# A change to a kernel

A Trainium2 kernel in raw Bass. Each change is traced through the code before it is run; then its result is given, and at the end why.

## The inputs

From the reference program:

~~~python
kernel_name = 'mk_xattn_ffn_d1_seqx_r4_fa3e8d'
~~~

The reference program's inputs, by name, type and shape:

~~~text
x: float32 [8, 256, 512]
fside_S2_0: float32 [256]
ctx_2048: float32 [8, 256, 512]
L0_xattn_k: float32 [32, 512]
L0_ffn_gate_w: float32 [8, 512]
L0_ffn_shared_wg: float32 [704, 512]
L0_ffn_shared_wu: float32 [704, 512]
L0_ffn_shared_wd: float32 [512, 704]
L0_ffn_exp_wg: float32 [8, 352, 512]
L0_ffn_exp_wu: float32 [8, 352, 512]
L0_ffn_exp_wd: float32 [8, 512, 352]
~~~

## The kernel

This version passes the check below. Parts that the changes do not touch are left out, as marked.

~~~python
from contextlib import ExitStack
import concourse.bass as bass
from concourse import mybir
ALU = mybir.AluOpType
ACT = mybir.ActivationFunctionType
AX_X = mybir.AxisListType.X
F32 = mybir.dt.float32
F16 = mybir.dt.float16
I32 = mybir.dt.int32
U32 = mybir.dt.uint32
P = 128
B, S, L = 8, 256, 512
NH = 8
H = S // NH
LB = L // P
HG = 8
G = H // HG
RG = HG * NH
TG = B * RG
Q = TG // P
T = B * S
COLS = B * NH * NH
E = 8
FF = 352
FK = -(-FF // P)
SFF = 704
SM = -(-SFF // P)
HALF = SFF % P
SH_GU = LB * 2 * SFF
SH_W = SH_GU + SM * L
SH_PIECE = 1024
SH_PIECES = -(-SH_W // SH_PIECE)
EX_W = 2 * LB * FF + FK * L
EX_PARTS = 4
EX_PIECE = EX_W // EX_PARTS
TILES = 2 * T // P + E - 1
TURNED_LAST = 2
EROWS = T + P
TROWS = E * EROWS + P
ROW_W = 2 * L + 16
SLOT = slice(L, L + 2)
RING = 4
FRONT = 2 * RING
EPS = 1e-5
ROUTE_SCALE = 2.5
WS = 256.0
SLOTS = -(-TILES // RING) * RING
CONST_W = 4 * P + 20 + SLOTS + Q + 1
KREV = L + P
SPLITS = 3
DVE_LOWS = (0, 1, 3, 5, 6, 7, 8, 9, 11) + tuple(range(2 * HG - 2, H, 2))
DOWN_AT = SM
WARM = 20
def xattn_moe(nc, x, ctx, ctx_hidden, skip, krev, gate_w, shared_w, expert_w, consts, table0, zeros, out):
    split_filters = nc.dram_tensor("split_filters", [H, 2 * KREV], F16).ap()
# ... lines 56 to 60 left out
    pair_words = nc.dram_tensor("pair_rows", [TROWS, ROW_W // 2], I32).ap()
    pair_rows = pair_words.bitcast(F16)
    with ExitStack() as stack:
        def sb(name, shape, dt):
            return stack.enter_context(nc.sbuf_tensor(name, shape, dt))
        def sem(name):
            return stack.enter_context(nc.semaphore(name))
        ps = stack.enter_context(nc.psum_tensor("banks", [P, 8, 512], F32))
        arena = sb("arena", [P, E * EX_W], F32)
        place = [0]
        def carve(words):
            place[0] += words
            return arena[:, place[0] - words:place[0]]
# ... lines 74 to 91 left out
        experts = arena[:, :].bitcast(F16)
        x_tok = [sb(f"x_tok{i}", [P, Q, L], F32) for i in range(2)] + [x_tok2]
        normed_rows = sb("normed", [P, Q * ROW_W // 2], F32)
        normed = normed_rows[:, 0:Q * L].rearrange("p (q l) -> p q l", q=Q)
# ... lines 96 to 104 left out
        stage = [stages[:, 0:EX_PIECE], stages[:, EX_PIECE:2 * EX_PIECE],
                 x_tok[1].rearrange("p q l -> p (q l)")[:, 0:EX_PIECE], mixT[:, 0:EX_PIECE]]
        early = {1: 3 * EX_W, 2: 4 * EX_W, 4: 5 * EX_W}
        pool_expert = 2
        pool_parts = (0, 1)
        def raw_piece(e, c):
            if e in early:
                return arena[:, early[e] + c * EX_PIECE:early[e] + (c + 1) * EX_PIECE]
            return stage[c]
        def high_done(e, c):
            return SH_PIECES + e * EX_PARTS + c + 1
        def low_count(e):
            return EX_PARTS * (e + 1) - (len(pool_parts) if e >= pool_expert else 0)
# ... lines 118 to 122 left out
        ident, block8, before, ones = (con[:, i * P:(i + 1) * P] for i in range(4))
# ... lines 124 to 183 left out
        by_token, by_hidden = ([t[:, EX_PIECE + i * FK * P:EX_PIECE + (i + 1) * FK * P].bitcast(F16) for i in range(2)]
                               for t in (x_tok[1].rearrange("p q l -> p (q l)"), mixT))
        whole = (FK - 1) * P
        hm_tail = slice(FK * P - FF + whole, FK * P)
# ... lines 188 to 228 left out
        mix_done = sem("mix_done")
        v_ready = sem("v_ready")
        skip_ready = sem("skip_ready")
        tokT_ready = sem("tokT_ready")
        tokT_done = sem("tokT_done")
# ... lines 234 to 277 left out
        bank = [ps[:, i, :] for i in range(8)]
        GATE, UP = bank[4], bank[5]
# ... lines 280 to 305 left out
        def turn_bank(name, g, k):
            n = sum(len(list(turns_of(*w))) for w in turn_order[:turn_order.index((name, g))])
            return bank[6 + (n + k) % 2]
        first_bank = bank[4:4 + Q]
        turned_bank = bank[5]
        def tile_bank(slot, half):
            return bank[2 * (slot % 2) + half][:, 0:FF]
        def out_bank(t):
            return bank[4 + (2 + t % 2 if isinstance(t, int) and t >= TILES - TURNED_LAST else 0)]
        def first_rows(half, b2):
            q = slice(2 * half, 2 * half + 2)
            return (x_tok[0][b2 * RG:(b2 + 1) * RG, q, :],
                    x_rows[0].rearrange("(q t) r l -> t r q l", t=2)[b2][:, q, :])
        def backward(raw, parts):
            return bass.AP(raw.tensor, raw.offset + L - 1, [raw.ap[0], [L, parts], [-1, L]])
        def toeplitz(s, part, d):
            return filt[s % 2][:, part * L + d * P:part * L + (d + 1) * P]
        def low_done(s, n=LB - 1):
            on_dve = sum(1 for i in DVE_LOWS if i <= s)
            if s in DVE_LOWS:
                return kvl_by_dve, on_dve + Q - 1
            return kvl_by_pool, LB * (s - on_dve) + n + 1
        def by_tile(v, q):
            c = COLS // Q
            return v.rearrange("p (a t) -> p a t", t=COLS)[:, :, q * c:(q + 1) * c]
        def heads(v):
            return v.rearrange("p (a r) -> p a r", r=RG)
        def gate_up_part(t, at, m):
            dims = [[2 * SFF, LB], [SFF - HALF, 1 if half_tile(m) else 2], [1, P]]
            return bass.AP(t.tensor, t.offset + at + m * P, [t.ap[0]] + dims)
        def shared_width(i):
            return LB * P if i == 0 else SH_PIECE
        def shared_loads(i):
            return 3 if i == DOWN_AT else 2 if 0 < i < DOWN_AT else 1
        def shared_raw(i):
            return shared_stage[i][:, 0:shared_width(i)]
        def as_piece(raw, i):
            return raw if i >= DOWN_AT else raw.rearrange("p (a h c) -> p a h c", a=LB, c=P)
        def shared_piece(i, down, gate_up):
            if i >= DOWN_AT:
                return down[:, (i - DOWN_AT) * SH_PIECE:(i - DOWN_AT + 1) * SH_PIECE]
            return gate_up_part(gate_up, 0, i)
        def down_bank(g, q):
            return bank[q] if g == G - 2 else bank[4 + (q if g == G - 1 else q % 2)]
        def half_tile(m):
            return isinstance(m, int) and m == 0
# ... lines 352 to 356 left out
        def _(sp):
            def load_filter(s):
                sp.wait_ge(filt_ready, s)
                sp.dma_start(filt_raw.rearrange("p (t l) -> p t l", t=2), filters[s]).then_inc(filt_in, 16)
            def load_rows(dst, src, done):
                for b2 in range(2):
                    sp.dma_start(dst[b2 * RG:(b2 + 1) * RG, :, :],
                                 src.rearrange("(q t) r l -> t r q l", t=2)[b2]).then_inc(done, 16)
            def load_context(g):
                sp.wait_ge(skip_done, Q * g)
                load_rows(ctx_tok, ctx_rows[g], ctx_in[g])
            def load_hidden(g):
                sp.dma_start(cT[g % 2], ctx_hidden[g]).then_inc(cT_in[g], 16)
            def store(dst, src, done):
                for b2 in range(2):
                    sp.dma_start(dst.rearrange("(q t) r l -> t r q l", t=2)[b2],
                                 src[b2 * RG:(b2 + 1) * RG, :, :]).then_inc(done, 16)
# ... lines 374 to 389 left out
            def load_piece(e, c):
                done = early_in[e][c] if e in early else stage_in[c]
                sp.dma_start(raw_piece(e, c), expert_w[bass.ds(e, 1), :, c * EX_PIECE:(c + 1) * EX_PIECE]
                             .rearrange("e p n -> (e p) n")).then_inc(done, 16)
            def load_expert(e, *parts):
                for c in parts or range(EX_PARTS):
                    if e not in early:
                        sp.wait_ge(piece_l, low_count(0 if e == 3 else 3 if e == 5 else e - 1) - EX_PARTS + c + 1)
                    load_piece(e, c)
            def turn_rows(g):
                if g > 0:
                    sp.wait_ge(gu_ready, SM * g)
                for q in range(Q):
                    sp.wait_ge(xf_low, Q * g + q + 1)
                    sp.dma_start(xf[:, :, :, q * P:(q + 1) * P].rearrange("p t a c -> p (t a) c"),
                                 kept[g][:, q, 0:2 * L], transpose=True).then_inc(xf_in, 16)
# ... lines 406 to 417 left out
            load_filter(1)
            load_rows(x_tok[1], x_rows[1], x_in[1])
            sp.dma_start(pair_words[E * EROWS:TROWS, SLOT], table0[0:P, :]).then_inc(init_done, 16)
            sp.dma_start(pair_rows[E * EROWS:TROWS, 0:2 * L], zeros.bitcast(F16)).then_inc(init_done, 16)
# ... lines 422 to 442 left out
            for g in range(1, G):
# ... lines 444 to 452 left out
                if g >= 2:
                    sp.wait_ge(base_ready, Q * (g - 1))
                    store(out_rows[g - 2], x_tok[(g - 2) % 3], base_stored)
                if 1 < g < G - 1:
                    load_context(g + 1)
                load_filter(s0 + 4)
                if g == 1:
                    sp.wait_ge(shared_l, 7)
                    load_rows(x_tok[2], x_rows[2], x_in[2])
                elif g == 2:
                    sp.wait_ge(base_stored, 32)
                    load_rows(x_tok[0], x_rows[3], x_in[3])
                for h in range(5, HG + 2):
                    if s0 + h < H:
# ... lines 467 to 480 left out
            sp.wait_ge(base_ready, Q * (G - 1))
            store(out_rows[G - 2], x_tok[(G - 2) % 3], base_stored)
            load_expert(3)
            sp.wait_ge(base_stored, 32 * (G - 1))
# ... lines 485 to 493 left out
            def row_of(t):
                return sp.value_load(tile_row[0:1, bass.ds(t, 1)], min_val=0, max_val=TROWS - P)
            def load_tile(t, slot):
                sp.dma_start(xg[slot], pair_rows[bass.ds(row_of(t), P), 0:2 * L], transpose=True
                             ).then_inc(rows_in[slot], 16)
            def load_ids(t, slot):
                sp.dma_start(ids[slot][:], pair_words[bass.ds(row_of(t), P), SLOT]).then_inc(ids_in[slot], 16)
# ... lines 501 to 510 left out
            def turn_hidden(t, slot):
                if not isinstance(t, int) or t >= 2:
                    sp.wait_ge(r_down, t - 1)
                    if not isinstance(t, int):
                        sp.sem_inc(sp_passed, 1)
                sp.wait_ge(r_hl, t + 1)
                if not isinstance(t, int):
                    sp.sem_inc(sp_passed, 1)
                sp.dma_start(by_hidden[slot].rearrange("p (a t) -> p a t", t=P), by_token[slot], transpose=True
                             ).then_inc(hidden_in[slot], 16)
            for t in range(FRONT):
# ... lines 522 to 524 left out
                if t == 1:
                    load_expert(6, 3)
                    sp.wait_ge(base_ready, Q * G)
                    store(out_rows[G - 1], x_tok[(G - 1) % 3], base_stored)
                elif t >= RING:
                    sp.wait_ge(added[t % 2], 16 * (t // 2 - 1))
# ... lines 531 to 573 left out
            def second_outer(q):
                pool.wait_ge(tokT_done, q + 1)
                pairs_of = B // Q
                to = by_tile(kv[1], q).rearrange("p a (b j i) -> p a b j i", i=NH, j=NH)
                shape = [P, LB, NH, NH]
                for b in range(pairs_of):
                    a = slice(pairs_of * q + b, None, B)
                    v, c = (heads(t)[:, a, NH:2 * NH] for t in (vT[0], cT[0]))
                    last = nc.gpsimd.tensor_tensor(to[:, :, b], v[:, :, None, :].to_broadcast(shape),
                                                   c[:, :, :, None].to_broadcast(shape), ALU.mult)
                last.then_inc(kv_ready, 1)
            def first_inverse_root(half):
                q = slice(2 * half, 2 * half + 2)
                pool.wait_ge(first_var, half + 1)
                nc.gpsimd.tensor_tensor(rstd[:, q], var_eps[:, q], minus_half[:, q], ALU.pow).then_inc(first_rstd, 1)
            def low_parts(s):
                if s not in DVE_LOWS:
                    pool.wait_ge(kvh_ready, s + Q)
                    for lb in range(LB):
                        c = slice(lb * COLS, (lb + 1) * COLS)
                        nc.gpsimd.tensor_tensor(kvl[s % SPLITS][:, c], kv[s % 2][:, c], kvh[s % SPLITS][:, c],
                                                ALU.subtract).then_inc(kvl_by_pool, 1)
            def inverse_root(n):
                pool.wait_ge(var_ready, n)
                nc.gpsimd.tensor_tensor(rstd[:], var_eps[:], minus_half[:], ALU.pow).then_inc(rstd_ready, 1)
            def place(q, k):
                return bass.IndirectOffsetOnAxis(ap=row[:, q, k:k + 1], axis=0)
# ... lines 601 to 613 left out
            def piece(i):
                pool.wait_ge(piece_h, i + 1)
                nc.gpsimd.tensor_tensor(shared_piece(i, d_l, gu_l), as_piece(shared_raw(i), i),
                                        shared_piece(i, d_h, gu_h), ALU.subtract).then_inc(shared_l, 1)
            def expert_low(e, c):
                pool.wait_ge(piece_h, high_done(e, c))
                at, raw = e * (2 * EX_W) + c * EX_PIECE, raw_piece(e, c)
                for i in range(2):
                    w = slice(i * EX_PIECE // 2, (i + 1) * EX_PIECE // 2)
                    last = nc.gpsimd.tensor_tensor(experts[:, at + EX_W:at + EX_W + EX_PIECE][:, w], raw[:, w],
                                                   experts[:, at:at + EX_PIECE][:, w], ALU.subtract)
                last.then_inc(piece_l_pool, 1)
# ... lines 626 to 677 left out
            def before_of(t):
                return pool.value_load(tile_prev[0:1, bass.ds(t, 1)], min_val=16, max_val=16 * TILES)
# ... lines 680 to 692 left out
        def _(pe):
            turn = [0]
            def take():
                k = turn[0]
                turn[0] += 1
                if k >= 2:
                    pe.wait_ge(*turn_read[k - 2])
                return bank[6 + k % 2]
            def split_products(dst, w, x, n, first=0, end=None):
                for k in range(first, end or n):
                    (wh, wl), (xh, xl) = w(k), x(k)
                    nc.tensor.matmul(dst, wh, xh, start=(k == 0), stop=False)
                    nc.tensor.matmul(dst, wh, xl, start=False, stop=False)
                    last = nc.tensor.matmul(dst, wl, xh, start=False, stop=(k == n - 1))
                return last
# ... lines 708 to 720 left out
            def transpose_tile(dst, src, done):
                for lb in range(LB):
                    last = nc.tensor.transpose(dst[:, lb * P:(lb + 1) * P], src(lb), ident)
                last.then_inc(done, 1)
            def prepare(g, tiles=range(Q)):
                for q in tiles:
                    t = take()
                    pe.wait_ge(v_ready, Q * g + q + 1)
                    transpose_tile(t, lambda lb: normed[:, q, lb * P:(lb + 1) * P], tokT_ready)
            def skip_sum(g, q):
                t = take()
                pe.wait_ge(skip_ready, Q * g + q + 1)
                nc.tensor.matmul(t, block8, skipped[q % 2][:], start=True, stop=True).then_inc(skipsum_ready, 1)
            def mix_out(g, tiles=range(Q)):
                pe.wait_ge(mix_done, HG * (g + 1))
                for q in tiles:
                    transpose_tile(take(), lambda lb: mixT[:, lb * TG + q * P:lb * TG + (q + 1) * P], outT_ready)
            def logits(g):
                turn[0] += Q
                t = take()
                pe.wait_ge(xf_in, 16 * Q * (g + 1))
                pe.wait_ge(gate_split_l, 1)
                for q in range(Q):
                    last = split_products(
                        t[:, q * E:(q + 1) * E],
                        lambda lb: (xfh[:, lb, q * P:(q + 1) * P], xfl[:, lb, q * P:(q + 1) * P]),
                        lambda lb: (gate_h[:, lb * E:(lb + 1) * E], gate_l[:, lb * E:(lb + 1) * E]), LB)
                last.then_inc(logit_ready, 1)
            def ranks(g):
                t = take()
                pe.wait_ge(picked_ready, g + 1)
                nc.tensor.matmul(t[:, 0:(Q + 1) * E], before16, picked[:].rearrange("p q e -> p (q e)"), start=True, stop=False)
                for k in range(Q):
                    last = nc.tensor.matmul(t[:, (k + 1) * E:(Q + 1) * E].rearrange("p (q e) -> p q e", e=E), ones16,
                                            picked[:, k:k + 1, :].to_broadcast([P, Q - k, E]), start=False,
                                            stop=(k == Q - 1))
                last.then_inc(rank_ready, 1)
# ... lines 758 to 766 left out
                    def weights(lb):
                        c = bass.ds(lb * 2 * SFF + half * (SFF - HALF) + m * P, P)
                        return gu_h[:, c], gu_l[:, c]
# ... lines 770 to 772 left out
            def down_products(g, q, first=0, end=SM):
                dst, c = down_bank(g, q), slice(q * P, (q + 1) * P)
                for k in range(first, end):
                    w = slice(k * L, (k + 1) * L)
                    nc.tensor.matmul(dst, hTh[:, k, c], d_h[:, w], start=(k == 0), stop=False)
                    if half_tile(k):
                        last = nc.tensor.matmul(dst, hTh[0:HALF, k, c], d_l[0:HALF, w], start=False, stop=False)
                    else:
                        nc.tensor.matmul(dst, hTl[:, k, c], d_h[:, w], start=False, stop=False)
                        last = nc.tensor.matmul(dst, hTh[:, k, c], d_l[:, w], start=False, stop=(k == SM - 1))
                return last
# ... lines 784 to 811 left out
            for q in range(Q):
                pe.wait_ge(v_ready, q + 1)
                transpose_tile(first_bank[q], lambda lb: normed[:, q, lb * P:(lb + 1) * P], tokT_ready)
            first_convolve()
# ... lines 816 to 884 left out
            def weights_of(t):
                return pe.value_load(tile_w[0:1, bass.ds(t, 1)], min_val=0, max_val=(E - 1) * 2 * EX_W)
            def need_of(t):
                return pe.value_load(tile_need[0:1, t:t + 1], min_val=low_count(pool_expert), max_val=low_count(E - 1))
# ... lines 889 to 911 left out
            def tile_hidden(t):
                pe.wait_ge(r_hl, t)
                pe.wait_ge(r_hm, t + 1)
                for k in range(FK):
                    last = nc.tensor.transpose(turned_bank[:, k * P:(k + 1) * P], hm[:, k * P:(k + 1) * P], ident)
                last.then_inc(r_hT, 1)
# ... lines 918 to 960 left out
        def _(act):
            def turn_filter(s):
                act.wait_ge(filt_in, 16 * s)
                if s >= 2:
                    act.wait_ge(conv_ready, LB * (s - 1))
                nc.scalar.activation(filt[s % 2].rearrange("p (t l) -> p t l", t=2), backward(filt_raw, 2), ACT.Copy
                                     ).then_inc(filt_ready, 1)
            def high_parts(s):
                act.wait_ge(kv_ready, LB * s)
                if s >= SPLITS:
                    act.wait_ge(conv_ready, LB * (s - SPLITS + 1))
                nc.scalar.activation(kvh[s % SPLITS], kv[s % 2], ACT.Copy).then_inc(kvh_ready, 1)
            def first_filter_high():
                act.wait_ge(first_filt_in, 16)
                nc.scalar.activation(filt[0][:, 0:L].rearrange("p (t l) -> p t l", t=1),
                                     backward(filt_raw.bitcast(F32), 1), ACT.Copy, scale=WS).then_inc(first_filt_high, 1)
            def first_turned(q):
                act.wait_ge(tokT_ready, q + 1)
                nc.scalar.copy(vT[0].rearrange("p (a t) -> p a t", a=LB)[:, :, q * P:(q + 1) * P],
                               first_bank[q].rearrange("p (a t) -> p a t", a=LB)).then_inc(tokT_done, 1)
            def first_high_parts(q):
                act.wait_ge(first_kv, q + 1)
                nc.scalar.activation(by_tile(kvh[0], q), by_tile(kv[0], q), ACT.Copy).then_inc(kvh_ready, 1)
            def next_parts(s):
                if s < H:
                    turn_filter(s)
                if s + 1 < H:
                    high_parts(s + 1)
            def layer_norm(src, done, tiles=range(Q)):
                for q in tiles:
                    nc.scalar.activation(normed[:, q, :], src[:, q, :], ACT.Identity, bias=shift[:, q:q + 1],
                                         scale=rstd[:, q:q + 1]).then_inc(done, 1)
            def values(g):
                act.wait_ge(v_shift_ready, g)
                act.wait_ge(skip_ready, Q * g)
                layer_norm(x_tok[g % 3], v_ready)
            def turned(g, tiles=range(Q)):
                if g >= 2:
                    act.wait_ge(mix_done, HG * (g - 1))
                for q in tiles:
                    act.wait_ge(tokT_ready, Q * g + q + 1)
                    nc.scalar.copy(vT[g % 2].rearrange("p (a t) -> p a t", a=LB)[:, :, q * P:(q + 1) * P],
                                   turn_bank("prep", g, q).rearrange("p (a t) -> p a t", a=LB)
                                   ).then_inc(tokT_done, 1)
            def feed_norm(g):
                act.wait_ge(shift_ready, g + 1)
                if g == 0:
                    act.wait_ge(shared_l, 6)
                elif g < G - 1:
                    act.wait_ge(rows_sent, 16 * 2 * Q * g)
                for q in range(Q):
                    if q >= 2:
                        act.wait_ge(xf_low, Q * g + q - 1)
                    x, by = x_tok[g % 3][:, q, :], dict(bias=shift[:, q:q + 1], scale=rstd[:, q:q + 1])
                    nc.scalar.activation(turn_bank("feed", g, q), x, ACT.Identity, **by).then_inc(xf_ready, 1)
                    nc.scalar.activation(kept[g][:, q, 0:L], x, ACT.Identity, **by).then_inc(xf_high, 1)
            def load_sigmoid(g):
                nc.scalar.activation(unused[:, 2 * g:2 * g + 1], ident[:, 0:1], ACT.Sigmoid)
            def load_silu(g):
                nc.scalar.activation(unused[:, 2 * g + 1:2 * g + 2], ident[:, 0:1], ACT.Silu)
            def scores(g):
                act.wait_ge(logit_ready, g + 1)
                nc.scalar.activation(score[:], turn_bank("xf", g, 0)[:, 0:Q * E].rearrange("p (q e) -> p q e", e=E),
                                     ACT.Sigmoid, scale=1 / WS).then_inc(score_ready, 1)
            def gated(g, m, gate=GATE):
                gated_silu(g, m, gate)
                gated_high(g, m)
            def gated_silu(g, m, gate=GATE):
                act.wait_ge(gu_ready, SM * g + m + 1)
                p = slice(0, HALF if half_tile(m) else P)
                if g == 0 and m in (1, 2):
                    act.wait_ge(skipsum_ready, Q + 2 * m)
                nc.scalar.activation(silu[p, :], gate[p, :], ACT.Silu, scale=1 / WS).then_inc(silu_ready, 1)
            def gated_high(g, m):
                p = slice(0, HALF if half_tile(m) else P)
                act.wait_ge(hm_done, SM * g + m + 2)
                if g > 0:
                    act.wait_ge(down_ready, Q * g)
                elif m == 2:
                    act.wait_ge(shared_l, SH_PIECES)
                nc.scalar.copy(hTh[p, bass.ds(m, 1), :].rearrange("p o t -> p (o t)"), hm[p, :]).then_inc(hh_ready, 1)
            def expert(e, *parts):
                for c in parts or range(EX_PARTS):
                    high = experts[:, e * (2 * EX_W) + c * EX_PIECE:e * (2 * EX_W) + (c + 1) * EX_PIECE]
                    if e == 3 and c == 0:
                        act.wait_ge(piece_l, low_count(1))
                    elif e == 4 and c == 0:
                        act.wait_ge(piece_l_pool, len(pool_parts))
                        act.wait_ge(piece_l, low_count(pool_expert))
                    elif e == 5 and c == 0:
                        act.wait_ge(piece_l, low_count(4))
                    if e in early:
                        act.wait_ge(early_in[e][c], 16)
                    else:
                        act.wait_ge(stage_in[c], 16 * (1 + [0, 3, 5, 6, 7].index(e)))
                    nc.scalar.activation(high, raw_piece(e, c), ACT.Copy, scale=WS).then_inc(piece_h, 1)
            def expert_for_pool(e, c):
                act.wait_ge(early_in[e][c], 16)
                raw = raw_piece(e, c)
                at = e * (2 * EX_W) + c * EX_PIECE
                nc.scalar.activation(experts[:, at:at + EX_PIECE], raw, ACT.Copy, scale=WS)
                nc.scalar.activation(raw, raw, ACT.Copy, scale=WS).then_inc(piece_h, 1)
            def shared(i):
                act.wait_ge(shared_in[i], 16 * shared_loads(i))
                raw = shared_raw(i)
                nc.scalar.activation(shared_piece(i, d_h, gu_h), as_piece(raw, i), ACT.Copy, scale=WS)
                nc.scalar.activation(raw, raw, ACT.Copy, scale=WS).then_inc(piece_h, 1)
            for half in range(2):
                act.dma_start(*first_rows(half, 1)).then_inc(first_x_in[half], 16)
            act.dma_start(filt_raw.bitcast(F32), first_filter).then_inc(first_filt_in, 16)
            act.dma_start(con[:, 4 * P:CONST_W], consts[:, 4 * P:CONST_W]).then_inc(small_const_in, 16)
            act.wait_ge(filt_all_in, 16)
            nc.scalar.activation(filt_split[:, 0:KREV], filt_all, ACT.Copy, scale=WS).then_inc(filt_split_h, 1)
            nc.scalar.activation(filt_all, filt_all, ACT.Copy, scale=WS).then_inc(filt_split_h, 1)
            act.wait_ge(first_shift, 1)
            layer_norm(x_tok[0], v_ready, range(0, 2))
            act.wait_ge(first_shift, 2)
            layer_norm(x_tok[0], v_ready, range(2, Q))
            first_filter_high()
            for q in range(Q):
                first_high_parts(q)
                first_turned(q)
            high_parts(1)
            next_parts(1)
            act.wait_ge(small_in, 32)
            nc.scalar.activation(gate_h[:], gate_raw[:], ACT.Copy, scale=WS).then_inc(gate_split_h, 1)
            shared_at = {(0, 3): [0], (0, 4): [1], (0, 5): [2], (0, 6): [3], (0, 7): [4], (0, 8): [5], (1, 1): [6]}
            for g in range(G):
                s0 = g * HG
                for h in range(1, HG + 1):
                    if g == G - 1 and h == HG - 1:
                        break
                    if g == 1 and h == 2:
                        turn_filter(s0 + h + 1)
                        shared(7)
                        high_parts(s0 + h + 2)
                        shared(8)
                        load_sigmoid(0)
                        continue
                    for i in shared_at.get((g, h), ()):
                        shared(i)
                    if g == 0 and 5 <= h <= 6:
                        turned(1, range(2 * h - 10, 2 * h - 8))
                    elif g == 1 and h == 3:
                        scores(0)
                        load_silu(0)
                        gated(0, 0)
                        next_parts(s0 + h + 1)
                        continue
                    elif g == 1 and h in (4, HG):
                        turn_filter(s0 + h + 1)
                        gated(0, h - 3)
                        high_parts(s0 + h + 2)
                        continue
                    elif g == 1 and h == 5:
                        next_parts(s0 + h + 1)
                        values(2)
                        gated(0, 2)
                        turned(2, range(0, 2))
                        continue
                    elif g == 1 and h == 6:
                        turn_filter(s0 + h + 1)
                        turned(2, range(2, Q))
                        gated(0, 3)
                        high_parts(s0 + h + 2)
                        continue
                    elif g == 2 and h == 5:
                        turn_filter(s0 + h + 1)
                        gated_silu(1, 2)
                        high_parts(s0 + h + 2)
                        gated_high(1, 2)
                        turned(3, range(0, 2))
                        continue
                    elif g == 2 and h == 6:
                        turned(3, range(2, Q))
                        gated_silu(1, 3)
                        turn_filter(s0 + h + 1)
                        gated_high(1, 3)
                        high_parts(s0 + h + 2)
                        continue
                    if g > 0 and h == 3:
                        turn_filter(s0 + h + 1)
                        scores(g - 1)
                        load_silu(g - 1)
                        high_parts(s0 + h + 2)
                        gated(g - 1, 0)
                        continue
                    next_parts(s0 + h + 1)
                    if g == 0:
                        if h == 3:
                            values(1)
                    elif h == 1:
                        feed_norm(g - 1)
                    elif h == 2:
                        load_sigmoid(g - 1)
                    elif h > 3:
                        gated(g - 1, h - 3)
                        if 1 < g < G - 1 and h == 4:
                            values(g + 1)
            act.wait_ge(mix_done, H)
            expert(0, 0)
            gated_silu(G - 2, SM - 2)
            expert(0, 1)
            gated_high(G - 2, SM - 2)
            expert(0, 2)
            gated(G - 2, SM - 1)
            feed_norm(G - 1)
            expert(0, 3)
            expert(1)
            load_sigmoid(G - 1)
            expert_for_pool(pool_expert, 0)
            expert_for_pool(pool_expert, 1)
# ... lines 1173 to 1187 left out
            def tile_silu(t, slot):
                act.wait_ge(r_gate, t + 1)
                nc.scalar.activation(silu[:, 0:FF], tile_bank(slot, 0), ACT.Silu, scale=1 / WS).then_inc(r_silu, 1)
            def tile_out(t, slot, n):
                act.wait_ge(ids_in[slot], 16 * n)
                act.wait_ge(r_down, t + 1)
                if n > 1 if isinstance(n, int) else True:
                    act.wait_ge(added[slot % 2], 16 * ((RING // 2) * (n - 2) + slot // 2 + 1))
                nc.scalar.activation(yg[slot], out_bank(t), ACT.Copy, scale=ids[slot][:, 1:2].bitcast(F32)
                                     ).then_inc(r_y, 1)
            def tile_high(t, slot, n):
                act.wait_ge(r_hm, t + 1)
                if not isinstance(n, int) or n > 0:
                    act.wait_ge(hidden_in[slot], 16 * n)
                nc.scalar.copy(by_token[slot][:, 0:FK * P], hm[:, 0:FK * P]).then_inc(r_hh, 1)
            def tile_turned_high(t, slot):
                act.wait_ge(r_hT, t - (TILES - TURNED_LAST) + 1)
                nc.scalar.copy(by_hidden[slot][:, 0:FK * P], turned_bank[:, 0:FK * P]).then_inc(r_hh, 1)
# ... lines 1206 to 1228 left out
        def _(dve):
            steps = [0]
            def link(*ins):
                for i in ins:
                    i.then_inc(dve_step, 1)
                    steps[0] += 1
                dve.wait_ge(dve_step, steps[0])
            def filter_low():
                dve.wait_ge(filt_split_h, 2)
                nc.vector.tensor_tensor(filt_split[:, KREV:2 * KREV], filt_all, filt_split[:, 0:KREV], ALU.subtract
                                        ).then_inc(filt_split_l, 1)
            def first_moments(half):
                tiles, q2 = range(2 * half, 2 * half + 2), slice(2 * half, 2 * half + 2)
                dve.wait_ge(first_x_in[half], 32)
                link(*[nc.vector.bn_stats(stats[:, q, :], x_tok[0][:, q, :]) for q in tiles])
                link(*[nc.vector.bn_aggr(meanvar[:, q, :], stats[:, q, :]) for q in tiles])
                nc.vector.tensor_scalar(var_eps[:, q2], meanvar[:, q2, 1], EPS, None, ALU.add).then_inc(first_var, 1)
            def first_shift_by(half):
                q = slice(2 * half, 2 * half + 2)
                dve.wait_ge(first_rstd, half + 1)
                nc.vector.scalar_tensor_tensor(out=shift[:, q], in0=meanvar[:, q, 0], scalar=-1.0, in1=rstd[:, q],
                                               op0=ALU.mult, op1=ALU.mult).then_inc(first_shift, 1)
            def first_filter_low():
                dve.wait_ge(first_filt_high, 1)
                one = "p (t l) -> p t l"
                nc.vector.scalar_tensor_tensor(out=filt[0][:, L:2 * L].rearrange(one, t=1),
                                               in0=backward(filt_raw.bitcast(F32), 1), scalar=WS,
                                               in1=filt[0][:, 0:L].rearrange(one, t=1), op0=ALU.mult, op1=ALU.subtract
                                               ).then_inc(filt_ready, 1)
            def first_outer(q):
                dve.wait_ge(tokT_ready, q + 1)
                dve.wait_ge(cT_in[0], 16)
                pairs_of = B // Q
                v = first_bank[q].rearrange("p (a b r) -> p a b r", a=LB, b=pairs_of)[:, :, :, 0:NH]
                c = heads(cT[0])[:, :, 0:NH]
                to = by_tile(kv[0], q).rearrange("p a (b j i) -> p a b j i", i=NH, j=NH)
                shape = [P, LB, NH, NH]
                for b in range(pairs_of):
                    a = slice(pairs_of * q + b, None, B)
                    last = nc.vector.tensor_tensor(to[:, :, b], v[:, :, b, None, :].to_broadcast(shape),
                                                   c[:, a, :, None].to_broadcast(shape), ALU.mult)
                last.then_inc(first_kv, 1)
            def first_low(q):
                dve.wait_ge(kvh_ready, q + 1)
                nc.vector.tensor_tensor(by_tile(kvl[0], q), by_tile(kv[0], q), by_tile(kvh[0], q), ALU.subtract
                                        ).then_inc(kvl_by_dve, 1)
            def low_parts(s):
                if s in DVE_LOWS:
                    dve.wait_ge(kvh_ready, s + Q)
                    nc.vector.tensor_tensor(kvl[s % SPLITS], kv[s % 2], kvh[s % SPLITS], ALU.subtract
                                            ).then_inc(kvl_by_dve, 1)
            def finish(s, h, g):
                products(s, h, g)
                total(s, h)
            def products(s, h, g, blocks=range(LB)):
                if s > 0:
                    dve.wait_ge(mix_done, s)
                for n in blocks:
                    dve.wait_ge(conv_ready, LB * s + n + 1)
                    c = heads(cT[g % 2])[:, n * B:(n + 1) * B, h * NH:(h + 1) * NH]
                    nc.vector.tensor_tensor(
                        prod[:, n * COLS:(n + 1) * COLS].rearrange("p (b j i) -> p b j i", i=NH, j=NH),
                        bank[n].rearrange("p (b j i) -> p b j i", i=NH, j=NH),
                        c[:, :, None, :].to_broadcast([P, B, NH, NH]), ALU.mult).then_inc(prod_done, 1)
            def total(s, h):
                dve.wait_ge(prod_done, LB * s + LB)
                nc.vector.tensor_reduce(heads(mixT)[:, :, h * NH:(h + 1) * NH],
                                        prod.rearrange("p (a j i) -> p a j i", i=NH, j=NH), AX_X, ALU.add
                                        ).then_inc(mix_done, 1)
            def tile_moments(src, tiles):
                link(*[nc.vector.bn_stats(stats[:, q, :], src[:, q, :]) for q in tiles])
            def moments(src, tiles=range(Q)):
                tile_moments(src, tiles)
                link(*[nc.vector.bn_aggr(meanvar[:, q, :], stats[:, q, :]) for q in range(Q)])
                nc.vector.tensor_scalar(var_eps[:], meanvar[:, :, 1], EPS, None, ALU.add).then_inc(var_ready, 1)
            def shift_by(done):
                nc.vector.scalar_tensor_tensor(out=shift[:], in0=meanvar[:, :, 0], scalar=-1.0, in1=rstd[:],
                                               op0=ALU.mult, op1=ALU.mult).then_inc(done, 1)
            def value_moments(g):
                dve.wait_ge(x_in[g], 32)
                moments(x_tok[g % 3])
            def values(g):
                dve.wait_ge(rstd_ready, 2 * g - 1)
                shift_by(v_shift_ready)
            def skip_product(g, q):
                if q >= 2:
                    dve.wait_ge(skipsum_ready, Q * g + q - 1)
                if g > 0:
                    dve.wait_ge(hl_ready, SM * (g - 2) + 4 + q // 2 if g > 1 else 1 + q // 2)
                dve.wait_ge(v_ready, Q * g + q + 1)
                dve.wait_ge(ctx_in[g], 32)
                nc.vector.scalar_tensor_tensor(out=skipped[q % 2][:], in0=ctx_tok[:, q, :], scalar=skip_col[:, g:g + 1],
                                               in1=normed[:, q, :], op0=ALU.mult, op1=ALU.mult).then_inc(skip_ready, 1)
            def skip_term(g, q):
                dve.wait_ge(skipsum_ready, Q * g + q + 1)
                t, r = turn_bank("skip", g, q), x_tok[g % 3][:, q, :]
                link(nc.vector.tensor_tensor(t, t, ctx_tok[:, q, :], ALU.mult))
                nc.vector.tensor_tensor(r, t, r, ALU.add).then_inc(skip_done, 1)
            def feed_low(g, tiles=range(Q)):
                for q in tiles:
                    dve.wait_ge(xf_ready, Q * g + q + 1)
                    dve.wait_ge(xf_high, Q * g + q + 1)
                    nc.vector.tensor_tensor(kept[g][:, q, L:2 * L], turn_bank("feed", g, q), kept[g][:, q, 0:L],
                                            ALU.subtract).then_inc(xf_low, 1)
# ... lines 1333 to 1345 left out
            def pairs(g):
                pair_places(g)
                pair_weights(g)
# ... lines 1349 to 1365 left out
            def pair_weights(g):
                link(nc.vector.tensor_scalar(wsum[:], wsum[:], 1e-20, None, ALU.add))
                link(nc.vector.reciprocal(winv[:], wsum[:]))
                link(nc.vector.tensor_tensor(wtop[:], top[:, :, 0:2], winv[:, :, None].to_broadcast([P, Q, 2]), ALU.mult))
                slots = (first_slot[g], second_slot[:])
                link(*[nc.vector.tensor_scalar(slots[k][:, :, 1], wtop[:, :, k], ROUTE_SCALE / WS, None, ALU.mult)
                       for k in range(2)], nc.vector.tensor_copy(slots[0][:, :, 0].bitcast(I32), tok_ids[:]))
                nc.vector.tensor_copy(slots[1][:, :, 0].bitcast(I32), tok_ids[:]).then_inc(pair_ready, 1)
# ... lines 1374 to 1379 left out
                link(nc.vector.tensor_tensor_scan(n_end[:], ones[0:1, 0:E], n_f[:], 0.0, ALU.mult, ALU.add))
                link(nc.vector.scalar_tensor_tensor(out=t_no[:], in0=tile_no, scalar=float(-TILES),
                                                    in1=n_end[:, E - 1:E].to_broadcast([1, SLOTS]), op0=ALU.add, op1=ALU.add))
                shape = [1, SLOTS, E]
                link(nc.vector.tensor_tensor(past[:], t_no[:, :, None].to_broadcast(shape),
                                             n_end[:, None, :].to_broadcast(shape), ALU.is_ge),
                     nc.vector.tensor_scalar(t_empty[:], t_no[:], 0.0, float(E * EROWS), ALU.is_lt, ALU.mult),
                     nc.vector.tensor_scalar(tile_prev[:], tile_no, 1.0, None, ALU.add))
            def tile_rows():
                shape = [1, SLOTS, E]
                link(nc.vector.tensor_tensor(past_n[:], past[:], n_f[:, None, :].to_broadcast(shape), ALU.mult),
                     nc.vector.tensor_reduce(t_exp[:], past[:], AX_X, ALU.add),
                     nc.vector.tensor_tensor(t_no[:], t_no[:], t_empty[:], ALU.add),
                     nc.vector.tensor_scalar(tile_prev[:], tile_prev[:], 1, None, ALU.arith_shift_right))
                link(nc.vector.tensor_reduce(t_start, past_n[:], AX_X, ALU.add),
                     nc.vector.scalar_tensor_tensor(out=t_row[:], in0=t_exp[:], scalar=float(EROWS // P), in1=t_no[:],
                                                    op0=ALU.mult, op1=ALU.add),
                     nc.vector.tensor_tensor(t_empty[:], t_empty[:], t_exp[:], ALU.add))
                link(nc.vector.tensor_tensor(t_row[:], t_row[:], t_start, ALU.subtract),
                     nc.vector.tensor_scalar(tile_w[:], t_exp[:], float(E - 1), float(2 * EX_W), ALU.min, ALU.mult),
                     nc.vector.tensor_scalar(tile_need[:], t_exp[:], 2.0, float(E - 1), ALU.max, ALU.min))
                follows = slice(1, SLOTS)
                link(nc.vector.tensor_scalar(tile_need[:], tile_need[:], float(EX_PARTS),
                                             float(low_count(pool_expert) - pool_expert * EX_PARTS), ALU.mult, ALU.add),
                     nc.vector.tensor_tensor(t_exp[:, follows], t_exp[:, follows], t_empty[:, 0:SLOTS - 1], ALU.is_equal),
                     nc.vector.tensor_copy(t_start, tile_prev[:]))
                link(nc.vector.tensor_tensor(t_start[:, follows], t_start[:, follows], t_exp[:, follows], ALU.subtract))
                all_landed = float(16 * ((TILES - 1) // 2))
                link(nc.vector.tensor_scalar(tile_prev[:], t_start, 16.0, None, ALU.mult),
                     nc.vector.tensor_scalar(last_two[:], t_start[:, TILES - 2:TILES], -1.0, float((TILES - 1) // 2),
                                             ALU.mult, ALU.add))
                link(nc.vector.tensor_tensor(last_own[:], last_two[:, 0:1], last_two[:, 1:2], ALU.mult))
                link(nc.vector.tensor_scalar(last_own[:], last_own[:], -16.0, all_landed, ALU.mult, ALU.add))
                nc.vector.tensor_scalar(tile_row[:], t_row[:], float(E * EROWS // P), float(P), ALU.min, ALU.mult
                                        ).then_inc(tiles_ready, 1)
            def gated(g, m, up=UP):
                gated_product(g, m, up)
                gated_low(g, m)
            def gated_product(g, m, up=UP):
                dve.wait_ge(silu_ready, SM * g + m + 1)
                if not isinstance(m, int) or SM * g + m > 0:
                    dve.wait_ge(hl_ready, SM * g + m)
                p = slice(0, HALF if half_tile(m) else P)
                if half_tile(m):
                    up = GATE[HALF:2 * HALF, :]
                nc.vector.scalar_tensor_tensor(out=hm[p, :], in0=up, scalar=1 / WS, in1=silu[p, :], op0=ALU.mult,
                                               op1=ALU.mult).then_inc(hm_done, 1)
            def gated_low(g, m):
                dve.wait_ge(hh_ready, SM * g + m + 1)
                p = slice(0, HALF if half_tile(m) else P)
                one = "p o t -> p (o t)"
                low = hTh[HALF:2 * HALF, 0:1, :] if half_tile(m) else hTl[p, bass.ds(m, 1), :]
                nc.vector.tensor_tensor(low.rearrange(one), hm[p, :], hTh[p, bass.ds(m, 1), :].rearrange(one), ALU.subtract
                                        ).then_inc(hl_ready, 1)
            def add_shared(g, q):
                dve.wait_ge(down_ready, Q * g + q + 1)
                r = x_tok[g % 3][:, q, :]
                nc.vector.scalar_tensor_tensor(out=r, in0=down_bank(g, q), scalar=1 / WS, in1=r, op0=ALU.mult,
                                               op1=ALU.add).then_inc(base_ready, 1)
            def mixed_tile(g, q):
                dve.wait_ge(outT_ready, Q * g + q + 1)
                r = x_tok[g % 3][:, q, :]
                nc.vector.scalar_tensor_tensor(out=r, in0=turn_bank("out", g, q), scalar=1 / WS, in1=r,
                                               op0=ALU.mult, op1=ALU.add).then_inc(x1_done, 1)
            def mixed_moments(g, second=False):
                dve.wait_ge(x1_done, Q * g + (Q if second else 2))
                if second:
                    moments(x_tok[g % 3], range(2, Q))
                else:
                    tile_moments(x_tok[g % 3], range(0, 2))
            def mixed(g):
                mixed_tile(g, 0)
                mixed_tile(g, 1)
                mixed_moments(g)
                mixed_tile(g, 2)
                mixed_tile(g, 3)
                mixed_moments(g, True)
            def mixed_shift(g):
                dve.wait_ge(rstd_ready, 2 * g + 2 if g < G - 1 else 2 * G - 1)
                shift_by(shift_ready)
            def expert_piece(e, c):
                at = e * (2 * EX_W) + c * EX_PIECE
                dve.wait_ge(piece_h, high_done(e, c))
                nc.vector.scalar_tensor_tensor(
                    out=experts[:, bass.ds(at + EX_W, EX_PIECE)], in0=raw_piece(e, c), scalar=WS,
                    in1=experts[:, bass.ds(at, EX_PIECE)], op0=ALU.mult, op1=ALU.subtract).then_inc(piece_l, 1)
            def expert(e, *parts):
                for c in parts or range(EX_PARTS):
                    expert_piece(e, c)
            first_moments(0)
            first_moments(1)
            first_shift_by(0)
            filter_low()
            first_shift_by(1)
            first_outer(0)
            first_outer(1)
            first_filter_low()
            first_low(0)
            first_outer(2)
            first_low(1)
            first_outer(3)
            first_low(2)
            first_low(3)
            dve.wait_ge(small_const_in, 16)
            dve.wait_ge(masks_in, 16)
            nc.vector.tensor_copy(next_row[:], first_row).then_inc(hm_done, 1)
            nc.vector.tensor_copy(masks16[:], con[:, 2 * P:4 * P])
            nc.vector.tensor_scalar(picked[:, Q, :], iota8, 0.0, None, ALU.mult)
            skip_product(0, 0)
            skip_product(0, 1)
            products(0, 0, 0, range(0, LB - 1))
            low_parts(1)
            products(0, 0, 0, range(LB - 1, LB))
            total(0, 0)
            skip_term(0, 0)
            skip_product(0, 2)
            skip_term(0, 1)
            skip_product(0, 3)
            for h in range(1, HG):
                low_parts(h + 1)
                finish(h, h, 0)
                if h == 1:
                    value_moments(1)
                elif h == 2:
                    values(1)
                    skip_term(0, 2)
                    skip_term(0, 3)
                elif h == 3:
                    dve.wait_ge(gate_split_h, 1)
                    nc.vector.scalar_tensor_tensor(out=gate_l[:], in0=gate_raw[:], scalar=WS, in1=gate_h[:],
                                                   op0=ALU.mult, op1=ALU.subtract).then_inc(gate_split_l, 1)
            for g in range(1, G):
                s0 = g * HG
                if g == 1:
                    products(s0, 0, g, range(0, LB - 1))
                    low_parts(s0 + 1)
                    products(s0, 0, g, range(LB - 1, LB))
                    mixed_tile(0, 0)
                    mixed_tile(0, 1)
                    mixed_tile(0, 2)
                    dve.wait_ge(outT_ready, Q * g)
                    total(s0, 0)
                    mixed_tile(0, 3)
                    mixed_moments(0)
                    mixed_moments(0, True)
                    products(s0 + 1, 1, g, range(0, 1))
                elif g == 2:
                    low_parts(s0 + 1)
                    products(s0, 0, g)
                    mixed(g - 1)
                    add_shared(g - 2, 0)
                    total(s0, 0)
                    add_shared(g - 2, 1)
                else:
                    low_parts(s0 + 1)
                    products(s0, 0, g)
                    mixed_tile(g - 1, 0)
                    mixed_tile(g - 1, 1)
                    mixed_moments(g - 1)
                    mixed_tile(g - 1, 2)
                    dve.wait_ge(outT_ready, Q * g)
                    total(s0, 0)
                    add_shared(g - 2, 0)
                    mixed_tile(g - 1, 3)
                    add_shared(g - 2, 1)
                    mixed_moments(g - 1, True)
                mixed_shift(g - 1)
                low_parts(s0 + 2)
                if g > 1:
                    feed_low(g - 1)
                    add_shared(g - 2, 2)
                    add_shared(g - 2, 3)
                if g == 1:
                    products(s0 + 1, 1, g, range(1, LB))
                    feed_low(0, range(0, 1))
                    total(s0 + 1, 1)
                    feed_low(0, range(1, 3))
                    products(s0 + 2, 2, g, range(0, 1))
                    low_parts(s0 + 3)
                    feed_low(0, range(3, Q))
                    products(s0 + 2, 2, g, range(1, LB))
                    total(s0 + 2, 2)
                else:
                    finish(s0 + 1, 1, g)
                    low_parts(s0 + 3)
                    finish(s0 + 2, 2, g)
                low_parts(s0 + 4)
                if g == 1:
                    products(s0 + 3, 3, g, range(0, LB - 1))
                gated(g - 1, 0)
# ... lines 1570 to 1654 left out
            def tile_gated(t, slot):
                if not isinstance(t, int) or t > 0:
                    dve.wait_ge(r_hl, t)
                dve.wait_ge(r_gu, t + 1)
                dve.wait_ge(r_silu, t + 1)
                up = tile_bank(slot, 1)
                nc.vector.scalar_tensor_tensor(out=hm[:, 0:whole], in0=up[:, 0:whole], scalar=1 / WS,
                                               in1=silu[:, 0:whole], op0=ALU.mult, op1=ALU.mult)
                nc.vector.scalar_tensor_tensor(out=hm[:, hm_tail], in0=up[:, whole:FF], scalar=1 / WS,
                                               in1=silu[:, whole:FF], op0=ALU.mult, op1=ALU.mult).then_inc(r_hm, 1)
            def tile_low(t, slot):
                dve.wait_ge(r_hm, t + 1)
                dve.wait_ge(r_hh, t + 1)
                nc.vector.tensor_tensor(by_token[slot][:, FK * P:2 * FK * P], hm[:, 0:FK * P],
                                        by_token[slot][:, 0:FK * P], ALU.subtract).then_inc(r_hl, 1)
            def tile_turned_low(t, slot):
                dve.wait_ge(r_hh, t + 1)
                nc.vector.tensor_tensor(by_hidden[slot][:, FK * P:2 * FK * P], turned_bank[:, 0:FK * P],
                                        by_hidden[slot][:, 0:FK * P], ALU.subtract).then_inc(r_hl, 1)
# ... lines 1674 to 1710 left out
def kernel(x, fside_S2_0, ctx_2048, L0_xattn_k, L0_ffn_gate_w, L0_ffn_shared_wg, L0_ffn_shared_wu, L0_ffn_shared_wd,
# ... lines 1712 to 1715 left out
    def rows(w, n):
        w = w.reshape(*w.shape[:-2], n, P, w.shape[-1])
        w = np.moveaxis(w, -3, -2)
        return w.reshape(*w.shape[:-2], n * w.shape[-1])
    def padded(w, n):
        return np.concatenate([w, np.zeros((*w.shape[:-1], n - w.shape[-1]), w.dtype)], -1)
# ... lines 1722 to 1733 left out
    arrays = {
        "x": a["x"], "ctx": a["ctx"],
        "ctx_hidden": a["ctx"].reshape(B, G, RG, LB, P).transpose(1, 4, 3, 0, 2).reshape(G, P, LB * TG),
        "skip": np.tile(a["skip"].reshape(G, RG).T, (2, 1)),
# ... lines 1738 to 1745 left out
    args = [nc.dram_tensor(k, v.shape, mybir.dt.from_np(v.dtype), kind="ExternalInput").ap() for k, v in arrays.items()]
    out = nc.dram_tensor("out", (T + P, L), F32, kind="ExternalOutput").ap()
# ... lines 1748 to 1751 left out
~~~

## The check

Each version is built for the chip and then run in the instruction-level simulator with its race detector on. The run must end, and the outputs must be finite and agree with the reference within bounds. A version can fail by a data race, a semaphore race, a deadlock, NaN or inf, wrong values, a read of memory that it has not written, or a refusal by the build. The simulator fills memory that was never written with NaN and refuses most reads of bytes that still belong to an earlier tile.

## Change 1, to the kernel above

~~~diff
--- before.py
+++ after.py
@@ -1074,10 +1074,15 @@
             nc.scalar.activation(filt_all, filt_all, ACT.Copy, scale=WS).then_inc(filt_split_h, 1)
             act.wait_ge(first_shift, 1)
             layer_norm(x_tok[0], v_ready, range(0, 2))
+            first_filter_high()
+            first_high_parts(0)
             act.wait_ge(first_shift, 2)
-            layer_norm(x_tok[0], v_ready, range(2, Q))
-            first_filter_high()
-            for q in range(Q):
+            layer_norm(x_tok[0], v_ready, range(2, 3))
+            first_high_parts(1)
+            layer_norm(x_tok[0], v_ready, range(3, Q))
+            first_turned(0)
+            first_turned(1)
+            for q in range(2, Q):
                 first_high_parts(q)
                 first_turned(q)
             high_parts(1)
@@ -1467,16 +1472,16 @@
                 for c in parts or range(EX_PARTS):
                     expert_piece(e, c)
             first_moments(0)
+            filter_low()
+            first_shift_by(0)
             first_moments(1)
-            first_shift_by(0)
-            filter_low()
+            first_outer(0)
             first_shift_by(1)
-            first_outer(0)
             first_outer(1)
             first_filter_low()
             first_low(0)
+            first_low(1)
             first_outer(2)
-            first_low(1)
             first_outer(3)
             first_low(2)
             first_low(3)
~~~

### Trace

1. The diff, in order.
 - ACT hunk: `first_filter_high()` and `first_high_parts(0)` move ahead of the wait `first_shift >= 2`; `layer_norm` of tiles 2 and 3 is split around `first_high_parts(1)`; `first_turned(0)` and `(1)` follow tile 3. Touched: normed, filt[0], filt_raw, kv[0], kvh[0], vT[0], banks 4 to 7, and v_ready, first_filt_high, first_kv, kvh_ready, tokT_ready, tokT_done.
 - DVE hunk: `filter_low()` moves before both shifts; `first_moments(1)` moves after `first_shift_by(0)`; `first_outer(0)` moves before `first_shift_by(1)`; `first_low(1)` moves before `first_outer(2)`. Touched, among others: stats, meanvar, var_eps, shift, filt_split, kv[0], kvl[0], and first_var, first_shift, filt_split_l, first_kv, kvl_by_dve.

2. Does DVE's start block? `first_moments(0)` gives first_var=1. `filter_low` waits `filt_split_h, 2`; ACT gives both increments before its first wait on first_shift, needing only filt_all_in, small DMA issues aside. Pool's `first_inverse_root(0)` gives first_rstd=1, so `first_shift_by(0)` gives first_shift=1. The issuer of the filt_all load is left out; in the printed lines nothing ties it to first_var=2.

3. First trip on ACT. Tiles 0 and 1 give v_ready=2. `first_filter_high` needs `first_filt_in, 16`, whose DMA ACT issued earlier. `first_high_parts(0)` needs first_kv=1. DVE reaches `first_outer(0)` after `first_moments(1)`, which needs only first_x_in[1]=32. It also needs tokT_ready=1, given by PE after v_ready=1, and cT_in[0]. Apart from first_x_in[1]=32, no value of the second half is required, so kvh_ready=1 arrives.

4. Middle trip. ACT waits first_shift=2. DVE, past `first_outer(0)`, needs first_rstd=2 from Pool, fed by first_var=2 already given. Tile 2 then gives v_ready=3. `first_high_parts(1)` needs first_kv=2: `first_outer(1)` needs tokT_ready=2, available since v_ready=2. Tile 3 gives v_ready=4.

5. Last trips. DVE does `first_filter_low` (first_filt_high=1), `first_low(0)` (kvh_ready 1), and `first_low(1)` (kvh_ready 2). ACT gives the second before tile 3 and does not need `first_outer(2)` for it. `first_outer(2)` needs tokT_ready=3, then ACT's `first_high_parts(2)` sees first_kv=3; q=3 repeats with 4. No cycle appears among these queues. Pool's surrounding order is partly left out.

6. Are the scratch slices safe? `first_moments(1)` writes stats and meanvar columns 2:4 while `first_shift_by(0)` reads 0:2. Pool uses var_eps[:, q] and rstd[:, q] of its own half. ACT reads shift columns 0 and 1 while DVE later writes 2:4. bn_stats to bn_aggr to the add are joined by `link`, whose count follows trace order, so the dve_step values remain consistent.

7. Can ACT and DVE meet in a PSUM bank? The Trainium skill's PSUM page says that even two reads of one bank and quadrant collide. first_bank[q] is bank 4+q. DVE reads bank 4 in `first_outer(0)`, bank 5 in `first_outer(1)`. ACT reads bank 4 in `first_turned(0)` only after its own first_kv 1 and 2 waits, and bank 5 after first_kv=2. For q=2 and 3 each turned copy follows `act.wait_ge(first_kv, q + 1)`. PE's transposes go to bank 4 + q, and each reader has tokT_ready. Closed.

8. Does `second_outer(q)` still see vT[0] and cT[0]? It waits tokT_done=q+1; tokT_done still counts tiles 0,1,2,3. The cT load reaches it through DVE's `cT_in[0]`, first_kv and ACT. `high_parts(1)` still waits kv_ready=4.

9. Does the earlier filt[0] write overtake anything? filt_raw is overwritten by `load_filter(1)` only after filt_ready=1, which DVE gives after first_filt_high, so both reads are done. Even if filt[0] shared bytes with filt_all (carving is left out), `filter_low` still precedes first_shift=1 on DVE's queue. The Trainium skill calls that queue strict FIFO, and no such sharing is printed.

10. Do the low parts have their operands? `first_low(1)` reads tile 1 of kv[0] and kvh[0]: kvh_ready=2 follows ACT's wait first_kv=2, covering DVE's own read after write. by_tile columns are 128q to 128q+127 in each 512 block, so `first_outer(2)` is disjoint. kvl_by_dve still ends at 4, the value `low_done(0)` gives (1+3). The bodies of first_convolve are left out, but tile order in kvh_ready and kvl_by_dve is unchanged.

11. Are banks 6 and 7 released as before? ACT's relative order high 2, turned 2, high 3, turned 3 is unchanged, and DVE still runs `skip_product(0, 0)` after `first_low(3)`. Left-out PE waits keep the same counts.

12. Weighing: no fault found. The riskiest new access is ACT's read of banks 4 and 5 in the delayed `first_turned`, closed by `act.wait_ge(first_kv, q + 1)` ahead of it. Residual risk lies in left-out Pool order and carving. The forecast is a pass.

Verdict before the run: it passes the check (chance of passing: 91 in 100).

### Result

The version passed the check.

## Why change 1 passed

A near version failed with a data race:

~~~text
PsumBankConflict: PSUM bank conflict (core 0): DVE READ(banks) and the earlier Activation READ(banks) both use PSUM bank 4, partitions 0-31, and nothing orders them: the earlier instruction is Activation instruction #9 and engine DVE is only synchronized with Activation instructions through #7.
Prior Instruction I-7437 : ACT TensorCopy wait:S[tokT_ready]>=1 out=[dt.float32@arena_set+12288:[[34816, 128], [512, 4], [1, 128]]] in=[dt.float32@banks_set+2048:[[4096, 128], [1, 512]]]  update:S[tokT_done]++1
[cut]
~~~

From that version to this one:

~~~diff
--- before.py
+++ after.py
@@ -1075,6 +1075,4 @@
             act.wait_ge(first_shift, 1)
             layer_norm(x_tok[0], v_ready, range(0, 2))
-            first_turned(0)
-            first_turned(1)
             first_filter_high()
             first_high_parts(0)
@@ -1083,7 +1081,9 @@
             first_high_parts(1)
             layer_norm(x_tok[0], v_ready, range(3, Q))
+            first_turned(0)
+            first_turned(1)
             for q in range(2, Q):
+                first_high_parts(q)
                 first_turned(q)
-                first_high_parts(q)
             high_parts(1)
             next_parts(1)
~~~

The delayed `first_turned` is the place most likely to break. Both it and `first_outer(q)` read `first_bank[q]`, which is bank 4 + q, on ACT and on DVE, and `tokT_ready` alone does not order one read against the other. The order comes from `act.wait_ge(first_kv, q + 1)` in `first_high_parts(q)`: DVE increments `first_kv` on the last product of `first_outer(q)`, after its reads of that bank. In this version `first_high_parts(0)` and `first_high_parts(1)` stand before `first_turned(0)` and `first_turned(1)`, and the loop runs `first_high_parts(q)` before `first_turned(q)` for 2 and 3.

The near version put both copies straight after the first `layer_norm`, ahead of any `first_kv` wait, and swapped the pair in the loop. Its message shows the result: the ACT TensorCopy waits only `tokT_ready>=1`, reads `banks_set+2048` (bank 4), and a DVE read of bank 4, partitions 0-31, is unordered with it. The DVE instruction is likely one of `first_outer(0)`, since the message as printed does not name it. The deciding rule is the message's and the Trainium skill's PSUM page's: two engines on one bank and quadrant must be ordered, reads included.

On a chip. No chip run of this version is shown, and a pass in the simulator leaves that open.

The trace in hindsight. The forecast was right. Step 7 decided it: it names the two readers of banks 4 to 7 and the `first_kv` wait ahead of each copy. The near version's message confirms that hazard, and the pass settles it for this order in the simulator.
Steps 5 and 11 leave Pool's order and PE's waits partly to omitted lines, and step 9 leaves the carving of filt[0] and filt_all open; step 2 rests on an omitted load of filt_all. The pass settles the blocking doubts of steps 2 and 5 in the simulator. Whether filt[0] shares bytes with filt_all stays unprinted, though no race was reported.

To carry over. When copies out of PSUM are moved within one engine's queue, check that a wait on the other reader's completion still precedes each copy, or that the other reader waits for the copy, because a wait on the producer alone does not order two readers of one bank.
